# A change to a kernel

A Trainium2 kernel in Tile. Each change is traced through the code before it is run; then its result is given, and at the end why.

## The inputs

From the reference program:

~~~python
kernel_name = 'mk_xattn_seq_d1_seqx_r2_da25b8'
~~~

The reference program's inputs, by name, type and shape:

~~~text
x: float32 [4, 2048, 512]
ctx_1024: float32 [4, 77, 512]
mask_BxSxS2_bk1: bool [4, 2048, 77]
L0_xattn_wq: float32 [512, 512]
L0_xattn_wk: float32 [512, 512]
L0_xattn_wv: float32 [512, 512]
L0_xattn_wo: float32 [512, 512]
L0_xattn_gamma: float32 [512]
L0_xattn_beta: float32 [512]
~~~

## The kernel

This version passes the check below.

~~~python
import contextlib
from contextlib import ExitStack
import concourse.bass as bass
import concourse.tile as tile
from concourse import mybir
from concourse._compat import with_exitstack
F32 = mybir.dt.float32
F32R = mybir.dt.float32r
BF16 = mybir.dt.bfloat16
U8 = mybir.dt.uint8
AF = mybir.ActivationFunctionType
ALU = mybir.AluOpType
AX = mybir.AxisListType
PSUM = bass.MemoryType.PSUM
P = 128
D = 512
H = 16
HD = 32
NK = 77
TAIL_K = 19
NK2 = NK + TAIL_K
NP = H // 2
PW = 160
GH = 4
NG = H // GH
KW = 4 * NK + D
HEADS = [GH * g + j for j in range(GH) for g in range(NG)]
NC_D = D // P
BLK = 256
GRP = 2 * BLK
PLACES = []
for b in range(4):
    cuts = sorted({0, NK - TAIL_K, NK} | ({48} if b < 3 else set()) | {k for k in range(NK) if (b * NK + k) % P == 0})
    for k0, k1 in zip(cuts, cuts[1:]):
        PLACES += [(b, k0, k1, a) for a in ((None,) if k0 < NK - TAIL_K else (0, 1))]
MASKED = -3.38e38
EPS = 1.0e-5
WARM = 9
SR = 64
NPB = 3
KSCALE = 1.0 / HD**0.5
LAST = 56
ORDER = """
E l0 l2 R1 R0 R3 C2 C0 C1 C3 g5 A0 A1 A3 A2 H2 p i3 g4 i2 S0 I2 j2 S1 T0.1 e0.1 T0.2 H0 T0.0 j3 e0.0 T1.0 T0.3 e0.2
T1.1 Q4 T1.2 e0.3 F0 T1.3 I0 e1.2 r0 n0 S2 q4 e1.0 S3 T2.3 T2.0 Q7 N Y0 x1 Q5 i5 F1 e1.1 F3 R2 e1.3 j5 i4 t0 T2.2 r1
F2 n1 e2.2 g6 T3.3 T3.0 T3.2 T2.1 j4 t1 P0.3s P0.2s P0.0s P0.5s e3.3 Q6 q6 G0 q7 B0 B2 e2.0 G3 G1 D0 e2.1 q5 e3.2 T3.1
P0.9s e2.3 r2 e3.1 e3.0 i6 G2 g7 P0.10s P0.11s S4 T4.3 e4.3 P0.7s T4.2 P0.8s i7 e4.2 B1 r3 Z1.s T4.0 e4.0 n2 T4.1 t2
Z0.s Q10 P0.4s n3 t3 P0.6s D2 P0.1s Z3.s S6 T6.2 T6.0 j6 D1 T6.3 P1.3s q10 T6.1 e4.1 r4 P1.0s P1.5s Q9 q9 e6.0 S5 T5.2
T5.0 e6.1 P1.2s P1.1s P1.8s j7 Q14 Z16.s P1.6s n4 t4 S7 Z2.s T7.3 e5.2 e6.3 e6.2 e7.3 T7.0 e7.0 T7.2 T5.3 T5.1 r6
P1.11s T7.1 e7.1 e7.2 q14 P1.10s P1.9s P1.7s P1.4s Q8 q8 Q11 q11 r7 Q13 n6 t6 e5.3 e5.1 e5.0 S9 T9.0 n7 T9.3 t7 r5 n5
V1 a1.1 a1.0 b1.0 x0 g8 i8 j8 g9 b1.1 T9.1 V0 a0.1 T9.2 Z8.s b0.1 x3 Z15.s O2 L1 i9 x2 S8 P3.6s P3.2s P3.8s j9 t5 e9.1
a0.0 b0.0 e9.2 e9.0 +2 T8.3 e8.3 T8.1 e8.1 =24.8 T8.0 e8.0 s2 T8.2 O3 +3 s3 q13 v1 P3.10s Z14.s P3.0s O0 P3.7s P3.9s
P3.1s Z4.s P3.5s e9.3 S10 T10.2 +0 Y1 Z13.s P3.4s x4 T10.3 e8.2 P3.11s P2.7s P2.8s P3.3s T10.1 e10.3 r9 k3 e10.1 T10.0
e10.0 e10.2 r8 n8 f3 P2.5s P2.6s n9 )3 Z5.s P2.4s O1 +1 Q15 q15 s1 t8 Q12 q12 S11 T11.2 T11.1 e11.2 T11.3 e11.3 k2 V3
S12 a3.0 a3.1 s0 v0 k0 P2.1s P2.9s f2 r10 n10 t9 P2.10s P2.3s P2.11s P2.0s P2.2s g11 b3.0 T12.2 Z9.s w3 e11.1 e12.2
i11 j11 b3.1 Z11.s x7 f0 P4.0s P4.1s P4.9s P4.5s P4.8s g10 x5 P4.3s Q18 T12.1 q18 T12.0 T12.3 e12.3 T11.0 e11.0 P4.6s
x6 P4.4s O7 +7 S13 t10 s7 r11 n11 T13.2 T13.3 V2 a2.0 T13.0 P4.11s T13.1 P4.10s P4.7s P4.2s a2.1 b2.1 t11 P5.5s )2 k1
f1 Q19 O6 P5.3s P5.2s P5.10s P5.4s e12.0 S14 T14.1 T14.3 e12.1 r12 n12 T14.0 T14.2 b2.0 +6 s6 P5.9s w2 g12 e13.2 P5.0s
i10 j10 q19 P5.6s P5.8s t12 Q17 q17 Q16 )0 e13.0 e13.3 e14.2 e13.1 r13 n13 v3 )1 S15 T15.2 T15.3 e14.3 P5.11s P5.7s
=16.8 V4 a4.0 L2 P5.1s T15.0 q16 g13 w0 T15.1 t13 P6.9s O5 +5 e14.1 e14.0 r14 x8 S16 s5 k6 f6 T16.0 T16.1 T16.3 w1 n14
T16.2 t14 O4 P6.2s P6.0s P6.3s Q21 q21 i12 e15.2 a4.1 k7 f7 j12 )7 +4 b4.0 b4.1 x11 P6.7s P6.10s Q22 q22 e15.0 e15.1
i13 e15.3 e16.3 e16.1 P6.8s r15 n15 e16.2 S17 T17.2 g14 P6.6s V5 a5.0 a5.1 e17.2 T17.1 T17.0 T17.3 x9 P6.5s s4 t15
P7.2s P6.1s P6.4s b5.0 P7.10s S18 T18.3 P6.11s e16.0 r16 O9 +9 T18.2 Q20 T18.0 q20 O8 +8 P7.1s s9 v2 e17.0 k5 s8 P7.6s
)6 j13 n16 t16 T18.1 e17.1 e18.2 e18.3 e17.3 r17 f5 v4 k9 n17 P7.5s w6 g15 P7.7s P7.9s Z6.s P7.0s )5 P7.11s f9 )9 S19
T19.3 T19.0 T19.2 Q23 q23 Q25 q25 V6 T19.1 t17 b5.1 S20 T20.2 T20.3 e18.0 e18.1 r18 P7.4s T20.0 w7 n18 k8 e19.0 i14
O11 a6.1 b6.1 T20.1 a6.0 b6.0 e19.3 x10 P7.8s P7.3s t18 O10 w9 P8.5s P8.2s P8.9s +11 P8.1s w5 e19.1 e19.2 r19 P8.0s
s11 +10 k4 n19 e20.3 s10 v5 e20.1 S21 T21.1 P8.11s x13 x12 f8 )8 P8.6s P8.3s P8.10s V7 a7.1 e20.0 a7.0 t19 Z7.s P8.8s
P9.4s T21.2 P9.2s Q24 q24 b7.0 P9.10s e21.1 i15 P9.9s Z10.s P9.5s e20.2 P8.7s P8.4s w8 T21.0 T21.3 j14 O12 P9.6s S22
T22.0 +12 T22.3 k10 k11 r20 n20 T22.2 T22.1 P9.0s O13 +13 P9.7s P9.11s e22.0 g17 s13 e21.2 e22.1 e21.0 P9.8s Z12.s
e21.3 P9.3s s12 v6 j15 b7.1 e22.2 Q26 x14 q26 t20 Q27 q27 r21 n21 S23 T23.3 T23.0 T23.1 g16 P9.1s e22.3 r22 V8 a8.1
b8.1 k13 e23.0 x15 a8.0 f4 t21 e23.3 e23.1 T23.2 e23.2 S24 T24.2 e24.2 T24.1 )4 b8.0 Q29 i17 n22 T24.3 f10 i16 )10 q29
T24.0 t22 f13 )13 e24.0 O14 +14 r23 e24.1 s14 S25 T25.0 T25.3 e25.3 n23 j16 T25.1 x16 O16 +16 e25.1 O15 +15 t23 s15 v7
O17 S26 T26.3 j17 e24.3 k15 T26.0 T25.2 P10.8s P10.4s r24 n24 V9 P10.7s P10.2s T26.1 k14 P10.0s w10 P10.6s P10.5s w13
P10.9s x17 P10.11s w4 +17 P10.1s P10.10s a9.1 b9.1 P10.3s e26.3 P11.5s s17 a9.0 e25.2 e25.0 T26.2 P11.3s P11.8s P11.7s
P11.1s P11.4s s16 v8 e26.0 k17 b9.0 f15 x19 P11.10s P11.2s Q28 q28 Q31 q31 g18 r25 n25 t24 P11.11s k12 g19 f17 k16 f16
)15 Q30 e26.1 q30 S27 T27.2 T27.3 T27.1 e27.2 V10 T27.0 e27.0 x18 e26.2 a10.1 t25 S28 T28.1 T28.2 f11 )11 r26 n26
P11.6s T28.0 P11.0s )17 P11.9s T28.3 w15 O19 +19 a10.0 b10.0 t26 P12.8s P12.0s P12.9s P12.3s w11 Q33 e27.3 P12.2s
P12.5s e28.1 e27.1 r27 f14 n27 b10.1 i19 i18 P12.7s O18 +18 s18 S29 T29.0 s19 v9 e28.2 w17 V11 a11.1 a11.0 T29.3 e28.3
b11.0 x23 P12.10s e28.0 k18 j18 t27 P12.4s x20 T29.2 e29.2 P12.1s O20 +20 O21 P13.8s P12.11s P13.5s P13.1s P12.6s
T29.1 P13.3s e29.1 e29.3 )14 w14 P13.2s s20 S30 j19 )16 T30.1 b11.1 T30.0 r28 n28 T30.3 e29.0 r29 e30.1 e30.0 k19
T30.2 e30.2 Q35 q35 Q32 q32 t28 S31 T31.1 T31.3 e31.3 T31.0 P13.0s q33 P13.9s x21 +21 w16 f18 n29 t29 T31.2 Q34 g20
P13.7s f19 )19 f12 e30.3 =40.8 q34 s21 O23 +23 )12 i20 j20 e31.2 =32.8 V12 a12.1 b12.1 a12.0 S32 T32.0 e32.0 T32.3 g21
P13.4s Q37 v10 k21 r30 n30 P13.11s P13.6s q37 T32.2 T32.1 P13.10s b12.0 x24 w19 O22 x22 +22 e31.0 s22 P14.1s e31.1 r31
s23 t30 S33 P14.2s T33.3 T33.0 P14.5s x25 P14.6s e32.3 k20 V13 w12 P14.0s a13.0 a13.1 e32.1 )18 g22 P14.11s P14.3s
e33.0 i21 x26 P14.7s f21 P14.9s n31 t31 f20 )20 P14.8s O25 T33.2 +25 O24 P14.4s P14.10s e33.2 e32.2 T33.1 e33.1 +24
P15.10s S34 T34.0 T34.2 e34.2 )21 s25 r32 T34.3 s24 Q39 q39 b13.1 e34.3 e33.3 P15.6s P15.7s j21 n32 v12 k24 w20 v11
k25 k23 T34.1 e34.1 e34.0 Q36 t32 r33 q36 b13.0 Q38 q38 w21 P15.2s P15.1s P15.8s P15.5s P15.4s P15.11s P15.0s S35
T35.2 T35.1 T35.0 P15.9s x27 P15.3s k22 V14 a14.1 a14.0 g23 n33 t33 P16.4s P16.7s f24 S36 T36.2 T36.1 P16.10s P16.8s
T36.3 r34 b14.1 f25 T36.0 e35.2 e35.0 e36.1 T35.3 )24 w24 P16.2s )25 n34 t34 O27 +27 P16.11s P16.6s w18 Q40 q40 O26
+26 S37 T37.2 T37.1 x29 T37.0 b14.0 P16.0s P16.9s f22 )22 e35.1 i22 e35.3 f23 )23 i23 r35 n35 j22 s27 V15 s26 v13 t35
T37.3 w22 P16.1s e36.0 x28 e37.1 e36.3 e36.2 P16.3s Q43 q43 e37.2 e37.0 a15.1 e37.3 r36 O29 k26 S38 T38.2 T38.0 T38.3
T38.1 e38.1 e38.0 P16.5s P17.1s P17.2s P17.6s O28 +29 +28 s28 s29 P17.7s g24 n36 r37 t36 j23 b15.1 a15.0 b15.0 v14
P17.0s f26 Q41 q41 n37 e38.2 P17.10s P17.8s P17.4s k27 w23 x31 k28 Q42 q42 S39 T39.2 P17.5s w25 T39.1 T39.3 e38.3 f27
k29 i24 P17.11s V16 a16.0 t37 j24 e39.3 r38 b16.0 n38 x30 P17.3s P17.9s S40 T40.3 T40.1 T39.0 e40.3 e39.1 P18.10s
P18.11s P18.8s P18.3s x32 P18.2s )26 P18.1s P18.6s P18.9s x33 O30 +30 s30 T40.0 O31 +31 t38 Q47 T40.2 a16.1 e39.0
e39.2 r39 n39 f28 s31 v15 b16.1 e40.2 e40.0 f29 )29 )28 S41 T41.3 e40.1 e41.3 T41.2 t39 V17 g25 T41.0 a17.1 T41.1
e41.2 L3 P18.4s P18.7s Q45 r40 w26 P18.5s b17.1 P18.0s P19.6s g27 n40 w28 P19.8s q47 Q44 q44 k31 f31 k30 f30 a17.0 i25
j25 S42 T42.1 P19.0s P19.1s P19.7s O33 e41.1 e41.0 )27 T42.0 T42.2 T42.3 e42.3 b17.0 O32 r41 +33 e42.0 s33 t40 S43 +32
e42.2 P19.9s P19.10s T43.2 P19.3s x34 w29 T43.0 P19.11s P19.2s T43.3 g26 x35 P19.5s P19.4s e42.1 T43.1 r42 n41 n42 s32
v16 t41 e43.3 V18 a18.0 a18.1 Q46 Q50 )31 =48.8 e43.1 e43.0 q46 q45 P20.5s i27 j27 P20.3s S44 P20.1s P20.9s x38 w27
q50 b18.0 P20.10s P20.7s T44.1 T44.0 x37 w31 T44.2 t42 O34 k33 T44.3 f33 e43.2 i26 k32 e44.0 e44.1 S45 T45.0 r43
P20.2s P20.6s T45.1 e45.1 P20.4s e44.2 T45.3 e45.3 +34 s34 Q48 O35 b18.1 q48 +35 s35 T45.2 e44.3 j26 r44 n43 t43 )30
f32 v17 n44 e45.2 )33 k35 P20.11s w30 Q51 V19 e45.0 P20.0s k34 a19.1 S46 T46.3 T46.2 T46.0 e46.0 P20.8s P21.9s e46.2
e46.3 )32 T46.1 e46.1 Q49 b19.1 f34 )34 r45 t44 f35 )35 S47 T47.1 T47.0 e47.1 =56.8 P21.0s n45 q49 O36 x36 g29 i29
a19.0 +36 q51 T47.2 T47.3 r46 n46 j29 O37 +37 s37 b19.0 P21.7s P21.3s P21.6s t45 s36 P21.4s e47.3 e47.2 e47.0 S48
T48.2 T48.1 w34 x39 P21.11s g28 P21.1s r47 P21.8s V20 a20.0 b20.0 P21.2s e48.2 v18 w33 k37 P21.5s n47 P21.10s x40
P22.5s P22.1s f37 )37 k36 e48.1 w32 P22.0s P22.3s O39 +39 T48.3 s39 O38 T48.0 +38 s38 v19 t47 P22.6s P22.10s Q54 q54
P22.4s f36 )36 a20.1 e48.0 i28 j28 t46 k39 f39 )39 S49 V21 x41 P22.9s w37 P22.2s P22.11s e48.3 P23.5a a21.1 b20.1
P23.2s k38 f38 T49.0 r48 n48 w36 P23.11a T49.1 e49.1 e49.0 P22.8s Q53 T49.3 e49.3 b21.1 q53 T49.2 e49.2 a21.0 g30
P22.7s O40 P23.6s +40 S50 x43 T50.2 T50.0 e50.0 P23.3s T50.3 e50.3 s40 b21.0 O41 +41 s41 v20 )38 g31 P23.9s x42 T50.1
e50.1 r49 P23.10s n49 e50.2 k40 f40 )40 k41 P23.1s P23.4s t48 x45 Q52 q52 P23.8s P23.7s Q55 q55 S51 T51.3 e51.3 T51.1
T51.2 r50 n50 V22 a22.0 a22.1 P23.0a i31 j31 t49 e51.1 P24.10a S52 T52.0 T52.2 e51.2 e52.2 T52.1 T52.3 b22.0 f41 )41
O43 +43 T51.0 w40 w38 P24.2s P24.9a P24.1a P24.0s P24.11s t50 b22.1 e51.0 e52.3 e52.0 P24.6s O42 r51 n51 P24.7s s43
+42 w39 P24.4s S53 T53.0 s42 v21 T53.3 e53.0 P24.3a x44 i30 V23 a23.0 j30 P24.5s t51 P25.6s P25.4s w35 P24.8s T53.2
T53.1 e52.1 e53.1 r52 n52 b23.0 k43 f43 e53.3 k42 x47 P25.2s P25.8s Q59 O45 +45 s45 q59 x49 S54 T54.0 P25.0s T54.2
P25.9s P25.5s e53.2 e54.0 e54.2 T54.3 )43 P25.3g w43 P25.1s O44 +44 s44 x46 a23.1 v22 Q58 t52 f42 S55 T55.3 r53 n53
k44 k45 T55.1 e54.3 T54.1 e54.1 T55.2 e55.2 P25.10a q58 T55.0 P25.7a Q56 Q57 V24 a24.0 e55.1 t53 q57 q56 S56 b23.1 O47
)42 f44 )44 T56.0 T56.2 x58 w42 a24.1 b24.1 w44 r54 T56.1 T56.3 +47 b24.0 s47 P26.5s P25.11s P26.3s P26.4g e55.3 e56.0
f45 )45 P26.8g P26.6g P26.1s O46 e55.0 r55 +46 s46 n54 t54 O49 +49 x59 P26.0s x61 P26.7g S57 T57.1 T57.0 e56.1 T57.2
x48 e56.3 w45 e56.2 r56 v23 k46 P26.11s P26.10g T57.3 V25 P26.9a P26.2a w41 x57 x63 x53 e57.0 n55 t55 P27.5s S58
P27.6s T58.2 a25.0 e57.3 e57.2 e57.1 n56 P27.9s P27.8g T58.0 a25.1 e58.0 f46 P27.1g )46 Q60 k47 P27.0s w46 x50 x60 q60
b25.0 P27.11g r57 n57 T58.3 T58.1 e58.1 e58.2 t56 e58.3 Q62 S59 T59.3 s49 T59.1 T59.2 q62 P27.10g x62 e59.3 P27.4a O48
+48 r58 s48 b25.1 f47 P27.3g T59.0 P27.2g t57 P27.7a Q61 q61 )47 w47 e59.2 Q63 q63 v24 k48 k49 V26 a26.0 b26.0 n58
P28.4g x52 P28.0s S60 T60.3 T60.1 P28.10g x51 x55 P28.5s P28.1s T60.2 f49 P28.6g P28.3g P28.2g e59.0 e59.1 r59 n59 f48
P28.7g a26.1 b26.1 P28.11a T60.0 t58 O50 +50 V27 e60.1 e60.2 e60.3 P28.8s S61 T61.3 T61.0 T61.2 )49 e60.0 t59 O51 +51
T61.1 P28.9a a27.1 r60 s51 e61.3 b27.1 e61.2 s50 O52 P29.8s P29.5s S62 T62.1 T62.0 P29.9s e61.0 T62.3 P29.10s P29.11a
e61.1 r61 P29.2s a27.0 P29.6s P29.4g P29.3g P29.7g +52 b27.0 O53 +53 P29.0g n60 t60 P29.1g x56 e62.0 x54 v25 k51 T62.2
e62.3 k50 w49 e62.1 V28 a28.1 a28.0 n61 t61 P30.8s f51 )48 w48 P30.5g P30.3g f50 S63 T63.1 T63.2 T63.3 T63.0 b28.1
e62.2 e63.1 P30.2a r62 n62 )51 P30.6s P30.0s P30.4s P30.1s b28.0 P30.9s P30.11s P30.10s O55 O54 V29 +54 s53 +55 s52
v26 t62 P30.7s U62.11s U62.5g e63.0 e63.3 a29.1 b29.1 U62.0s U62.6s e63.2 a29.0 h63.1 h63.0 m63.0 m63.1 U62.7s k52
b29.0 O57 &57 ~57 U62.3s U62.9s U62.2s O56 s55 s54 U62.10a t63 U63.1s U63.2s y57 U63.4s O59 &59 V30 a30.0 a30.1 f52
v27 ~59 U63.8g &56 s56 y56 U62.8a U63.0s U63.7g U62.4a U63.3g U63.6g b30.0 b30.1 U62.1s U63.10g U63.9a k54 U63.5s
U63.11s O58 &58 s58 y58 u56 u59 y59 )52 w52 u58 O61 &61 z59 u57 z57 z58 w57 O60 k55 f55 k53 w59 &60 z56 ~61 y61 W62
c62 d62 f54 u61 z61 )55 W63 X63 w51 w56 w58 )54 w54 ~60 y60 u60 )50 c63 d63 f53 z60 w60 w55 w61 w50 O62 &62 s62 u62
y62 O63 s63 )53 w53 z62 w62 u63 y63 z63 w63
"""
ALONE = {int(w[1:]) for w in ORDER.split() if w[0] in "u@"}
SLOTS = {
    "mm": (
        "5012367450123456702315467023614372546310642574032165070153462705627345064723517024635120462314507614"
        "2304312567025341025430167234501453701274301560147325614530716354027146325410637250463421573064213075"
        "1320764137601264710267045312604123576201746217450632471427635142367052065732410637247652043102653706"
        "2534705632015436205461720302176203651724631250467315462753406127034207364512063742103747063217453162"
        "7405361276524134527106345610273260715627341073426501375064"
    ),
    "q": "1010101010101010",
    "xth": "10101010101010101",
    "xtl": "10101010101010101",
    "xtf": "010101010101010110101010101010",
    "PT": "10100101010101010101010101010101011",
    "B": "0101011010101010101010101010101010",
    "AH": "1001010101010101010101010101010101",
    "AL": "1001010101010101010101010101010101",
    "o": "765401234567215640520163527645132045173620154730264705316407215",
    "nm": "0120120121021021021021021021021021021021021021021021021021021021",
    "sum": "0120120121021021021021021021021021021021021021021021021021021021",
    "ri": "0120120120102102102102102102102102102102102102102102102102102102",
    "st": "012012012012012012012012012012012012012012012012012012012012",
    "mv": "0120120120120102102102102102",
    "rn": "0120121020120120120120120120",
    "mb": "0101",
    "m8": "0000",
}
@with_exitstack
def xattn_layernorm(
    ctx: ExitStack,
    tc: tile.TileContext,
    x: bass.AP,
    xT: bass.AP,
    xT0: bass.AP,
    kin: bass.AP,
    mask: bass.AP,
    wq: bass.AP,
    wv: bass.AP,
    wo: bass.AP,
    gamma: bass.AP,
    beta: bass.AP,
    out: bass.AP,
):
    nc = tc.nc
    NB = mask.shape[0]
    TPB = mask.shape[2]
    NT = NB * TPB
    NBLK = NT // 2
    ctx.enter_context(tc.manual_schedule())
    const = ctx.enter_context(tc.tile_pool(name="const", bufs=1))
    sb = ctx.enter_context(tc.tile_pool(name="sb", bufs=1))
    tiny = ctx.enter_context(tc.tile_pool(name="tiny", bufs=1))
    ps = ctx.enter_context(tc.tile_pool(name="ps", bufs=1, space=PSUM))
    slots = {tag: iter(places) for tag, places in SLOTS.items()}
    def buf(shape, dtype, tag, name):
        pool = tiny if shape[-1] <= H else sb
        return pool.tile(shape, dtype, tag=tag + next(slots[tag]), name=name)
    def once(held, key, shape, dtype, tag):
        if key not in held:
            held[key] = buf(shape, dtype, tag, f"{tag}_{key}")
        return held[key]
    def bank(name):
        return ps.tile([P, 512], F32, tag="mm" + next(slots["mm"]), name=name)
    const.tile([P, 96], F32, name="pad")
    wqh = const.tile([P, NC_D, D], F32R, name="wqh")
    wql = const.tile([P, NC_D, D], F32R, name="wql")
    woh = const.tile([P, NC_D, D], F32R, name="woh")
    wol = const.tile([P, NC_D, D], F32R, name="wol")
    kct = const.tile([P, NG, NB, NK2], F32, name="kct")
    vsb = const.tile([NK2, NB, 2, D // 2], F32, name="vsb")
    gam = const.tile([P, D], F32, name="gam")
    bet = const.tile([P, D], F32, name="bet")
    small = const.tile([P, 128], F32, name="small")
    ident = const.tile([P, D // 2], F32, name="ident")
    ident = ident[:, :P]
    mhalf, mneg, gates, eps = small[:, 0:2], small[:, 2:4], small[:, 4:5], small[:, 6:8]
    pbuf = [const.tile([P, NP, PW], F32, name=f"pbuf{i}") for i in range(NPB)]
    stage_a = buf([P, 2 * NC_D * D], F32, "PT", name="stage_a")
    stage_b = buf([P, 2, NC_D, D], F32, "PT", name="stage_b")
    wq_f = buf([P, NC_D, D], F32, "B", name="wq_f")
    kin_f = stage_a[:, : NC_D * KW].rearrange("p (c w) -> p c w", c=NC_D)
    ctx_h = buf([P, NC_D, NB * NK2], F32R, "B", name="ctx_h")
    wvh = [buf([P, D], F32R, "o", name=f"wvh{c}") for c in range(NC_D)]
    wv2 = [buf([P, 2, D], F32R, t, name=f"wvl{t}") for t in ("AH", "AL")]
    wvl = [wv2[c // 2][:, c % 2] for c in range(NC_D)]
    ctx_2 = [buf([P, 2, NB * NK2], F32R, t, name=f"ctx_l{t}") for t in ("AH", "AL")]
    ctx_s = [[ctx_h[:, c, : NB * NK], ctx_2[c // 2][:, c % 2, : NB * NK]] for c in range(NC_D)]
    def wview(w, c):
        return w[c * P : (c + 1) * P, :]
    def split(hi, lo, src):
        nc.scalar.copy(hi, src)
        nc.vector.tensor_tensor(lo, src, hi.bitcast(F32), ALU.subtract)
    def keys_of(h):
        return slice(TAIL_K, NK2) if h % 2 == 0 else slice(0, NK)
    fx, xh, xl, qd, qp, pts, m8s, mbs = {}, {}, {}, {}, {}, {}, {}, {}
    scs, nmax, sums, bts, ahs, als, pas = {}, {}, {}, {}, {}, {}, {}
    od, pos, mvs, rns, vd, ris, parts = {}, {}, {}, {}, {}, {}, {}
    ends, tmps = {}, {}
    pe_words = [w for w in ORDER.split() if w[0] in "HBQSVWXO"]
    def load_xT(g, c):
        fx[g, c] = buf([P, 2, GRP], F32, "xtf", name=f"xtf_{g}_{c}")
        nc.sync.dma_start(fx[g, c], xT[g, :, c : c + 2])
    def cast_xT(g, c):
        nc.scalar.copy(once(xh, g, [P, NC_D, GRP], F32R, "xth")[:, c : c + 2], fx[g, c])
    def split_xT(g, c):
        l = once(xl, g, [P, NC_D, GRP], F32R, "xtl")
        return nc.gpsimd.tensor_tensor(l[:, c : c + 2], fx.pop((g, c)), xh[g][:, c : c + 2].bitcast(F32), ALU.subtract)
    def q_rows(pq, m, g, rs):
        n = 0
        for c in range(NC_D):
            for w, r in ((wqh, xh), (wqh, xl), (wql, xh)):
                nc.tensor.matmul(pq, w[:, c, m * P : (m + 1) * P], r[g][:, c, rs], start=(n == 0), stop=(n == 11))
                n += 1
    def q_visit(g, m):
        pq = qp[g, m] = bank(f"pq_{g}_{m}")
        if g:
            q_rows(pq, m, g, slice(0, GRP))
        else:
            for i in range(2):
                q_rows(pq[:, i * BLK : (i + 1) * BLK], m + i, 0, slice(BLK, GRP))
    def q_evac(g, m):
        pq = qp.pop((g, m))
        if g:
            nc.vector.tensor_copy(once(qd, g, [P, NG, GRP], F32, "q")[:, m, :], pq)
        else:
            nc.vector.tensor_copy(qd[0][:, m : m + 2, BLK:], pq.rearrange("p (m r) -> p m r", m=2))
    def keys_part(pks, c):
        terms = ((woh, 0), (woh, 1), (wol, 0))
        steps = [(n, m) for n in range(3) for m in range(NG)] if c == 0 else [(n, m) for m in range(NG) for n in range(3)]
        for n, m in steps:
            w, i = terms[n]
            nc.tensor.matmul(
                pks[m][:, : NB * NK],
                w[:, c, m * P : (m + 1) * P],
                ctx_s[c][i],
                start=(c == 0 and n == 0),
                stop=(c == NC_D - 1 and n == 2),
            )
    def keys_evac(m, eng):
        pk = pks[m][:, : NB * NK].rearrange("p (b k) -> p b k", b=NB)
        for dst, src in ((kct[:, m, :, TAIL_K:], pk), (kct[:, m, :, :TAIL_K], pk[:, :, NK - TAIL_K :])):
            if eng is nc.scalar:
                eng.activation(dst, src, AF.Copy, scale=KSCALE)
            else:
                eng.tensor_scalar(dst, src, KSCALE, None, ALU.mult)
    def value_zeros():
        for a, z0 in ((0, 64), (1, 32), (1, 64)):
            nc.gpsimd.memset(vsb[z0 : z0 + 32, :, a], 0.0)
    def values(g):
        pv = vd[g] = bank(f"pv_{g}")
        rows = slice(g * P, min(g * P + P, NB * NK))
        n = 0
        for c in range(NC_D):
            for i, v in ((0, wvh), (0, wvl), (1, wvh)):
                nc.tensor.matmul(pv[: rows.stop - rows.start], ctx_s[c][i][:, rows], v[c], start=(n == 0), stop=(n == 11))
                n += 1
    def values_evac(g, eng):
        rows = min(P, NB * NK - g * P)
        vr = vd[g, 1] = buf([P, D], F32, "o", name=f"v_{g}")
        if eng is nc.scalar:
            eng.copy(vr[:rows], vd.pop(g)[:rows])
        else:
            eng.tensor_copy(vr[:rows], vd.pop(g)[:rows])
    def place(n, queue):
        b, k0, k1, cols = PLACES[n]
        g, r0 = divmod(b * NK + k0, P)
        src = vd[g, 1][r0 : r0 + k1 - k0].rearrange("p (a d) -> p a d", a=2)
        a = slice(0, 2) if cols is None else slice(cols, cols + 1)
        z0 = k0 + TAIL_K if cols == 1 else k0
        queue.dma_start(vsb[z0 : z0 + k1 - k0, b, a], src[:, a])
    def load_wv(c):
        nc.sync.dma_start(stage_b[:, 0, c], wview(wv, c))
    def cast_wv(c):
        nc.gpsimd.dma_start(wvh[c], wview(wv, c))
    def gate():
        nc.gpsimd.tensor_copy(gates, wq_f[:, NC_D - 1, D - 1 :])
    def split_wv(c):
        return nc.vector.tensor_tensor(wvl[c], stage_b[:, 0, c], wvh[c].bitcast(F32), ALU.subtract)
    def load_wo(c):
        nc.sync.dma_start(stage_b[:, 1, c], wview(wo, c))
    def cast_wo():
        nc.gpsimd.dma_start(woh, wo.rearrange("(c p) e -> p c e", p=P))
    def load_affine(i):
        nc.sync.dma_start((gam, bet)[i], (gamma, beta)[i].to_broadcast((P, D)))
    def split_wo(c):
        return nc.vector.tensor_tensor(wol[:, c], stage_b[:, 1, c], woh[:, c].bitcast(F32), ALU.subtract)
    def idents():
        nc.gpsimd.memset(ident, 0.0)
        nc.gpsimd.affine_select(ident, ident, [[-1, P]], ALU.not_equal, 1.0, base=0, channel_multiplier=1)
    def load_mask(b):
        m8s[b] = buf([P, TPB, NK2], U8, "m8", f"m8_{b}")
        nc.sync.dma_start(m8s[b], mask[b])
    def mask_bias(t, n, eng=None):
        b, t0 = divmod(t, TPB)
        ts = slice(t0, t0 + n)
        mb = once(mbs, b, [P, TPB, NK2], BF16, "mb")
        if eng is nc.scalar:
            eng.activation(mb[:, ts], m8s[b][:, ts], AF.Copy, scale=MASKED)
        else:
            return (nc.gpsimd if b else nc.vector).tensor_scalar(mb[:, ts], m8s[b][:, ts], MASKED, None, ALU.mult)
    def wait_for(later, earlier, reason):
        info = mybir.DependencyInfo(mybir.DependencyClass.Sync, mybir.DependencyReason.DATA)
        tc.add_manual_dep(later.ins, earlier.ins.name, info, reason=reason)
    def early_waits(mm, t):
        after = pe_words[pe_words.index(f"S{t}") + 1]
        for part in parts[int(after[1:])] if after[0] == "V" else ():
            wait_for(mm, part, "values' product waits ahead of the scores")
    def scores(t):
        qs, first = qd[t // 4], True
        rs = slice((t % 4) * P, (t % 4) * P + P)
        sc = scs[t] = [bank(f"sc_{t}_{j}") for j in range(GH)]
        for g in range(NG):
            for r0 in range(0, P, SR):
                for j in range(GH):
                    q = slice(HD * j, HD * (j + 1))
                    mm = nc.tensor.matmul(
                        sc[j][r0 : r0 + SR, g * NK : (g + 1) * NK],
                        qs[q, g, rs.start + r0 : rs.start + r0 + SR],
                        kct[q, g, t // TPB, keys_of(j)],
                        start=True,
                        stop=True,
                    )
                    if first:
                        early_waits(mm, t)
                    first = False
    def maxima(t, lo, hi):
        pb = pbuf[t % NPB]
        mb = mbs[t // TPB]
        nm = once(nmax, t, [P, H], F32, "nm")
        for h in HEADS[lo:hi]:
            g, j = divmod(h, GH)
            nc.vector.tensor_tensor_reduce(
                pb[:, h // 2, (h % 2) * NK : (h % 2 + 1) * NK],
                scs[t][j][:, g * NK : (g + 1) * NK],
                mb[:, t % TPB, keys_of(h)],
                -1.0,
                3.0e38,
                ALU.add,
                ALU.min,
                accum_out=nm[:, h : h + 1],
            )
    def exps(t, lo, hi):
        pb = pbuf[t % NPB]
        sm = once(sums, t, [P, H], F32, "sum")
        for h in HEADS[lo:hi]:
            nc.scalar.activation(
                pb[:, h // 2, (h % 2) * NK : (h % 2 + 1) * NK],
                pb[:, h // 2, (h % 2) * NK : (h % 2 + 1) * NK],
                AF.Exp,
                bias=nmax[t][:, h : h + 1],
                scale=-1.0,
                accum_out=sm[:, h : h + 1],
            )
    def recip(t):
        nc.vector.reciprocal(once(ris, t, [P, H], F32, "ri"), sums[t])
    def normalise(t):
        pv = pbuf[t % NPB][:, :, : 2 * NK].rearrange("p q (a k) -> p q a k", a=2)
        rv = ris[t].rearrange("p (q a) -> p q a", a=2)[:, :, :, None]
        return nc.gpsimd.tensor_tensor(pv, pv, rv.to_broadcast((P, NP, 2, NK)), ALU.mult)
    def half_view(ap, r):
        return ap.rearrange("p (g r a) -> p g r a", r=2, a=2)[:, :, r]
    def recip_half(t, r):
        nc.vector.reciprocal(half_view(once(ris, t, [P, H], F32, "ri"), r), half_view(sums[t], r))
    def normalise_half(t, r):
        pv = pbuf[t % NPB].rearrange("p (g r) w -> p g r w", r=2)[:, :, r, : 2 * NK]
        pv = pv.rearrange("p g (a k) -> p g a k", a=2)
        rv = half_view(ris[t], r)[:, :, :, None]
        nc.gpsimd.tensor_tensor(pv, pv, rv.to_broadcast((P, NG, 2, NK)), ALU.mult)
    def transp(t):
        b, tt = divmod(t, 2)
        bt = once(bts, b, [P, 5, 2 * NP * 32], F32, "B")
        if b < NBLK - 1:
            bt = bt.rearrange("p c (q t r) -> p c q t r", q=NP, t=2)[:, :, :, tt, :]
        else:
            bt = bt.rearrange("p c (t q r) -> p c q t r", q=NP, t=2)[:, :, :, tt, :]
        nc.vector.transpose(
            bt.rearrange("p c q r -> p q c r"),
            pbuf[t % NPB].rearrange("p q (c r) -> p q c r", c=5),
        )
    def regroup_part(b, n, queue, cols=slice(0, 2 * NP * 32)):
        pt = once(pts, b, [P, 4, 2, 2 * NP * 32], F32, "PT")
        c, i = divmod(n, 4)
        bt = bts[b][32 * i : 32 * i + 32, :, cols]
        src = bt[:, 2:3].to_broadcast((32, 2, cols.stop - cols.start)) if c == 2 else bt[:, c : c + 4 : 3]
        parts.setdefault(b, []).append(queue.dma_start(pt[32 * c : 32 * c + 32, i, :, cols], src))
    def regroup_tile(t, n, queue):
        tt = t % 2
        regroup_part(t // 2, n, queue, slice(tt * NP * 32, (tt + 1) * NP * 32))
    def av(b):
        pt = pts[b].rearrange("p i a (q t r) -> p i a q t r", q=NP, t=2)
        for i in range(2):
            pas[b, i] = bank(f"pa_{b}_{i}")
        for g in range(NG):
            for j in range(GH):
                h = g * GH + j
                nc.tensor.matmul(
                    pas[b, g // 2][HD * j : HD * (j + 1), (g % 2) * BLK : (g % 2 + 1) * BLK],
                    vsb[:, 2 * b // TPB, h % 2, HD * (h // 2) : HD * (h // 2 + 1)],
                    pt[:NK2, :, h % 2, h // 2].rearrange("p i t r -> p t i r"),
                    start=True,
                    stop=True,
                )
    def av_tile(t):
        b, tt = divmod(t, 2)
        pt = pts[b].rearrange("p i a (t q r) -> p i a t q r", q=NP, t=2)
        pas[b, tt] = bank(f"pa_{b}_{tt}")
        for g in range(NG):
            for j in range(GH):
                h = g * GH + j
                nc.tensor.matmul(
                    pas[b, tt][HD * j : HD * (j + 1), g * P : (g + 1) * P],
                    vsb[:, t // TPB, h % 2, HD * (h // 2) : HD * (h // 2 + 1)],
                    pt[:NK2, :, h % 2, tt, h // 2],
                    start=True,
                    stop=True,
                )
    def at_part(a, b, i, by_tile):
        if by_tile:
            return a[:, :, i * P : (i + 1) * P], pas[b, i].rearrange("p (m r) -> p m r", m=NG)
        return a[:, 2 * i : 2 * i + 2], pas[b, i].rearrange("p (m r) -> p m r", m=2)
    def av_hi(b, i, by_tile=False):
        nc.scalar.copy(*at_part(once(ahs, b, [P, NG, BLK], F32R, "AH"), b, i, by_tile))
    def av_lo(b, i, by_tile=False):
        l, pv = at_part(once(als, b, [P, NG, BLK], F32R, "AL"), b, i, by_tile)
        nc.vector.tensor_tensor(l, pv, at_part(ahs[b], b, i, by_tile)[0].bitcast(F32), ALU.subtract)
    def load_x(t):
        if t < LAST:
            od[t] = buf([P, D], F32, "o", name=f"o_{t}")
        else:
            od[t] = once(ends, t // 4, [P, 4, D], F32, "xth" if t < LAST + 4 else "xtl")[:, t % 4]
        nc.sync.dma_start(od[t], x[t * P : (t + 1) * P, :])
    def resid(t):
        pos[t] = bank(f"po_{t}")
        nc.tensor.matmul(pos[t], ident, od[t], start=True, stop=False)
    def o_proj(t):
        b, tt = divmod(t, 2)
        rs = slice(tt * P, tt * P + P)
        ah, al = ahs[b], als[b]
        first = t not in pos
        if first:
            pos[t] = bank(f"po_{t}")
        for c in range(NC_D):
            for n, (a, w) in enumerate(((ah, woh), (ah, wol), (al, woh))):
                nc.tensor.matmul(
                    pos[t],
                    a[:, c, rs],
                    w[:, c, :],
                    start=(first and c == 0 and n == 0),
                    stop=(c == NC_D - 1 and n == 2),
                )
    def residual(t):
        nc.vector.tensor_tensor(od[t], pos.pop(t), od[t], ALU.add)
    def residual_psum(t):
        nc.vector.tensor_tensor(pos[t], pos[t], od[t], ALU.add)
    def hold(t):
        nc.scalar.copy(once(tmps, t // 2, [P, 2, D], F32, "xtf")[:, t % 2], pos.pop(t))
    def residual_late(t):
        nc.gpsimd.tensor_tensor(od[t], tmps[t // 2][:, t % 2], od[t], ALU.add)
    def moments(t):
        b, tt = divmod(t, 2)
        st = buf([P, 6], F32, "st", name=f"st_{t}")
        nc.vector.bn_stats(st, od[t])
        nc.vector.bn_aggr(once(mvs, b, [P, 2, 2], F32, "mv")[:, tt, :], st)
    def rsqrt(b):
        rn = rns[b] = buf([P, 2, 2], F32, "rn", name=f"rn_{b}")
        mv = mvs[b]
        nc.gpsimd.tensor_tensor(rn[:, 0, :], mv[:, :, 1], eps, ALU.add)
        nc.gpsimd.tensor_tensor(rn[:, 0, :], rn[:, 0, :], mhalf, ALU.pow)
        nc.gpsimd.tensor_tensor(rn[:, 1, :], mv[:, :, 0], rn[:, 0, :], ALU.mult)
        nc.gpsimd.tensor_tensor(rn[:, 1, :], rn[:, 1, :], mneg, ALU.mult)
    def scale(t):
        o = od[t]
        tt = t % 2
        rn = rns[t // 2]
        nc.scalar.activation(o, o, AF.Identity, bias=rn[:, 1, tt : tt + 1], scale=rn[:, 0, tt : tt + 1])
    def gain(t):
        return nc.gpsimd.tensor_tensor(od[t], od[t], gam, ALU.mult)
    def shift(t):
        return nc.gpsimd.tensor_tensor(od[t], od[t], bet, ALU.add)
    def store(t):
        nc.sync.dma_start(out[t * P : (t + 1) * P, :], od.pop(t))
    def moments_one(t):
        st = buf([P, 6], F32, "st", name=f"st_{t}")
        nc.vector.bn_stats(st, pos.get(t, od[t]))
        mvs[t, 1] = tiny.tile([P, 4], F32, tag="mvt", bufs=len(ALONE), name=f"mvt_{t}")
        nc.vector.bn_aggr(mvs[t, 1][:, :2], st)
    def moments_act(t):
        mv = mvs[t, 1] = tiny.tile([P, 4], F32, tag="mvt", bufs=len(ALONE), name=f"mvt_{t}")
        nc.scalar.activation(od[t], pos[t], AF.Identity, scale=1.0 / D, accum_out=mv[:, 0:1])
        nc.scalar.activation(mv[:, 3:4], mv[:, 0:1], AF.Identity, scale=-(D**-0.5))
        nc.scalar.activation(od[t], pos[t], AF.Square, bias=mv[:, 3:4], scale=D**-0.5, accum_out=mv[:, 1:2])
    def rsqrt_one(t):
        mv = mvs[t, 1]
        nc.gpsimd.tensor_tensor(mv[:, 2:3], mv[:, 1:2], eps[:, :1], ALU.add)
        nc.gpsimd.tensor_tensor(mv[:, 2:3], mv[:, 2:3], mhalf[:, :1], ALU.pow)
    def recip_one(t):
        nc.vector.reciprocal(mvs[t, 1][:, 2:3], mvs[t, 1][:, 2:3])
    def shift_one(t):
        mv = mvs[t, 1]
        nc.gpsimd.tensor_scalar(mv[:, 3:4], mv[:, 0:1], mv[:, 2:3], -1.0, ALU.mult, ALU.mult)
    def scale_one(t):
        mv = mvs[t, 1]
        nc.scalar.activation(od[t], pos.pop(t, od[t]), AF.Identity, bias=mv[:, 3:4], scale=mv[:, 2:3])
    def centre(t):
        v = pos.get(t, od[t])
        nc.vector.scalar_tensor_tensor(v, v, mvs[t, 1][:, 0:1], gam, ALU.subtract, ALU.mult)
    def finish(t):
        nc.vector.scalar_tensor_tensor(od[t], pos.pop(t, od[t]), mvs[t, 1][:, 2:3], bet, ALU.mult, ALU.add)
    nc.gpsimd.memset(mhalf, -0.5)
    nc.gpsimd.memset(mneg, -1.0)
    nc.gpsimd.memset(eps, EPS)
    for pb in pbuf:
        nc.gpsimd.memset(pb[:, :, 2 * NK :], 0.0)
    pw = bank("pw")
    one = nc.const_aps.tensor(1.0, (P, 512), BF16)
    for i in range(WARM):
        nc.tensor.matmul(pw, one[:, :P], one, start=True, stop=True)
    for c in range(0, NC_D, 2):
        fx[0, c] = buf([P, 2, GRP], F32, "xtf", name=f"xtf_0_{c}")
    xh[0] = buf([P, NC_D, GRP], F32R, "xth", name="xth_0")
    xl[0] = buf([P, NC_D, GRP], F32R, "xtl", name="xtl_0")
    qd[0] = buf([P, NG, GRP], F32, "q", name="q_0")
    x0h, x0l = xh[0][:, :, :BLK], xl[0][:, :, :BLK]
    f0 = {c: fx[0, c].rearrange("p c r -> p (c r)").rearrange("p (h c r) -> p h c r", h=2, c=2) for c in (0, 2)}
    for c in range(NC_D):
        nc.sync.dma_start(kin_f[:, c], kin[:, c])
    for c in range(0, NC_D, 2):
        nc.sync.dma_start(f0[c][:, 0], xT0[0, :, c : c + 2])
        nc.sync.dma_start(wq_f[:, c], wview(wq, c))
        nc.sync.dma_start(wq_f[:, c + 1], wview(wq, c + 1))
    load_mask(0)
    for c in range(0, NC_D, 2):
        nc.sync.dma_start(f0[c][:, 1], xT0[1, :, c : c + 2])
    value_zeros()
    pks = [bank(f"pk_{m}") for m in range(NG)]
    for c in range(NC_D):
        ctx_f, wk_f = kin_f[:, c, : NB * NK], kin_f[:, c, NB * NK :]
        if c == 0:
            nc.vector.tensor_copy(ctx_s[c][0], ctx_f)
            nc.scalar.copy(woh[:, c], wk_f)
            nc.vector.tensor_tensor(ctx_s[c][1], ctx_f, ctx_s[c][0].bitcast(F32), ALU.subtract)
            nc.vector.tensor_tensor(wol[:, c], wk_f, woh[:, c].bitcast(F32), ALU.subtract)
        else:
            split(ctx_s[c][0], ctx_s[c][1], ctx_f)
            split(woh[:, c], wol[:, c], wk_f)
        keys_part(pks, c)
    pq0 = [bank(f"pq_0_{m}") for m in range(NG)]
    for c in range(NC_D):
        split(x0h[:, c], x0l[:, c], f0[c // 2 * 2][:, 0, c % 2])
        split(wqh[:, c], wql[:, c], wq_f[:, c])
        for m in range(NG):
            for n, (w, r) in enumerate(((wqh, x0h), (wqh, x0l), (wql, x0h))):
                nc.tensor.matmul(
                    pq0[m][:, :BLK],
                    w[:, c, m * P : (m + 1) * P],
                    r[:, c, :],
                    start=(c == 0 and n == 0),
                    stop=(c == NC_D - 1 and n == 2),
                )
    for m in range(0, NG, 2):
        keys_evac(m, nc.scalar)
        keys_evac(m + 1, nc.vector)
    for c in range(0, NC_D, 2):
        split(xh[0][:, c : c + 2, BLK:], xl[0][:, c : c + 2, BLK:], f0[c][:, 1])
    mask_bias(0, TPB)
    for m in range(0, NG, 2):
        nc.scalar.copy(qd[0][:, m, :BLK], pq0[m][:, :BLK])
        nc.vector.tensor_copy(qd[0][:, m + 1, :BLK], pq0[m + 1][:, :BLK])
    for c in range(0, NC_D, 2):
        fx[1, c] = stage_a[:, c * GRP : (c + 2) * GRP].rearrange("p (c r) -> p c r", c=2)
    q4, by = H // 4, {"s": nc.sync, "a": nc.scalar, "g": nc.gpsimd}
    ops = {
        "H": lambda k, part: q_visit(0, k), "I": lambda k, part: q_evac(0, k),
        "E": lambda k, part: gate(), "A": lambda k, part: load_wv(k), "C": lambda k, part: cast_wv(k),
        "F": lambda k, part: split_wv(k), "B": lambda k, part: values(k), "D": lambda k, part: values_evac(k, nc.vector),
        "o": lambda k, part: values_evac(k, nc.scalar),
        "R": lambda k, part: load_wo(k), "p": lambda k, part: cast_wo(), "G": lambda k, part: split_wo(k),
        "Y": lambda k, part: load_affine(k), "N": lambda k, part: idents(),
        "L": lambda k, part: load_mask(k), "M": mask_bias, "=": lambda k, part: mask_bias(k, part, nc.scalar),
        "l": lambda k, part: nc.sync.dma_start(fx[1, k], xT[1, :, k : k + 2]),
        "g": lambda k, part: load_xT(k // 2, k % 2 * 2),
        "i": lambda k, part: cast_xT(k // 2, k % 2 * 2), "j": lambda k, part: split_xT(k // 2, k % 2 * 2),
        "Q": lambda k, part: q_visit(*divmod(k, 4)), "q": lambda k, part: q_evac(*divmod(k, 4)),
        "S": lambda k, part: scores(k), "T": lambda k, part: maxima(k, q4 * part, q4 * part + q4),
        "e": lambda k, part: exps(k, q4 * part, q4 * part + q4), "r": lambda k, part: recip(k),
        "n": lambda k, part: normalise(k), "h": recip_half, "m": normalise_half, "t": lambda k, part: transp(k),
        "V": lambda k, part: av(k), "W": lambda k, part: av_tile(k), "a": av_hi, "b": av_lo,
        "c": lambda k, part: av_hi(k // 2, k % 2, True), "d": lambda k, part: av_lo(k // 2, k % 2, True),
        "x": lambda k, part: load_x(k), "X": lambda k, part: resid(k), "O": lambda k, part: o_proj(k),
        "+": lambda k, part: residual(k), "&": lambda k, part: residual_psum(k),
        "~": lambda k, part: moments_act(k), "s": lambda k, part: (moments_one if k in ALONE else moments)(k),
        "v": lambda k, part: rsqrt(k), "k": lambda k, part: scale(k), "f": lambda k, part: gain(k), ")": lambda k, part: shift(k),
        "u": lambda k, part: rsqrt_one(k), "y": lambda k, part: centre(k), "z": lambda k, part: finish(k),
        "w": lambda k, part: store(k), "*": lambda k, part: hold(k), "#": lambda k, part: residual_late(k),
        "$": lambda k, part: recip_one(k),
        "@": lambda k, part: (rsqrt_one(k), recip_one(k), shift_one(k)), "%": lambda k, part: scale_one(k),
    }
    shared = None
    for word in ORDER.split():
        op, (k, part) = word[0], (word[1:] + ".").split(".")[:2]
        if op in "PU":
            (regroup_part if op == "P" else regroup_tile)(int(k), int(part[:-1]), by[part[-1]])
        elif op == "Z":
            place(int(k), by[part])
        else:
            ins = ops[op](int(k or 0), int(part or 0))
            if op in "FG":
                shared = ins
            elif shared and op in "jnf)":
                wait_for(ins, shared, "VectorE's pass over two tiles of SBUF is begun ahead of GpSimd's")
                shared = None
def kernel(
    x,
    ctx_1024,
    mask_BxSxS2_bk1,
    L0_xattn_wq,
    L0_xattn_wk,
    L0_xattn_wv,
    L0_xattn_wo,
    L0_xattn_gamma,
    L0_xattn_beta,
):
    import numpy as np
    import concourse.bacc as bacc
    from concourse.bass_utils import run_bass_kernel_spmd
    x = np.asarray(x)
    c = np.asarray(ctx_1024)
    mk = np.asarray(mask_BxSxS2_bk1)
    B, S, Dm = x.shape
    NKc = c.shape[1]
    N = B * S
    xf = np.ascontiguousarray(x.reshape(N, Dm))
    arrays = {
        "x": xf,
        "xT": np.ascontiguousarray(xf.reshape(N // GRP, GRP, Dm // P, P).transpose(0, 3, 2, 1)),
        "xT0": np.ascontiguousarray(xf[:GRP].reshape(2, BLK, Dm // P, P).transpose(0, 3, 2, 1)),
        "kin": np.ascontiguousarray(
            np.concatenate(
                [
                    c.reshape(B * NK, Dm // P, P).transpose(2, 1, 0),
                    np.asarray(L0_xattn_wk).reshape(Dm // P, P, Dm).transpose(1, 0, 2),
                ],
                2,
            )
        ),
        "mask": np.ascontiguousarray(
            np.concatenate([mk[..., NK - TAIL_K :], mk], 2).reshape(B, S // P, P, NK2).transpose(0, 2, 1, 3)
        ),
        "wq": np.ascontiguousarray(L0_xattn_wq),
        "wv": np.ascontiguousarray(np.asarray(L0_xattn_wv).reshape(Dm, NP, 2, HD).transpose(0, 2, 1, 3).reshape(Dm, Dm)),
        "wo": np.ascontiguousarray(L0_xattn_wo),
        "gamma": np.ascontiguousarray(L0_xattn_gamma).reshape(1, Dm),
        "beta": np.ascontiguousarray(L0_xattn_beta).reshape(1, Dm),
    }
    nc = bacc.Bacc("TRN2", target_bir_lowering=False, num_devices=1, dynamic_dma_scratch_size=8192)
    args = [
        nc.dram_tensor(n, a.shape, mybir.dt.from_np(a.dtype), kind="ExternalInput").ap() for n, a in arrays.items()
    ]
    o = nc.dram_tensor("out", (N, Dm), F32, kind="ExternalOutput").ap()
    with tile.TileContext(nc, schedule_with_timeline_sim=True) as tc:
        xattn_layernorm(tc, *args, o)
    r = run_bass_kernel_spmd(nc, [arrays], core_ids=[0])
    return r.results[0]["out"].reshape(B, S, Dm)
~~~

## The check

Each version is built for the chip and then run in the instruction-level simulator with its race detector on. The run must end, and the outputs must be finite and agree with the reference within bounds. A version can fail by a data race, a semaphore race, a deadlock, NaN or inf, wrong values, a read of memory that it has not written, or a refusal by the build. The simulator fills memory that was never written with NaN and refuses most reads of bytes that still belong to an earlier tile. Tile gives a tile its slot at its first write; tiles of one tag take their slots in the order in which the code first writes them, while other ready work may be reordered; a deadlock over slots is found when the kernel is built.

## Change 1, to the kernel above

~~~diff
--- before.py
+++ after.py
@@ -40,6 +40,7 @@
 NPB = 3
 KSCALE = 1.0 / HD**0.5
 LAST = 56
+FUSED = range(4, 24)
 ORDER = """
 E l0 l2 R1 R0 R3 C2 C0 C1 C3 g5 A0 A1 A3 A2 H2 p i3 g4 i2 S0 I2 j2 S1 T0.1 e0.1 T0.2 H0 T0.0 j3 e0.0 T1.0 T0.3 e0.2
 T1.1 Q4 T1.2 e0.3 F0 T1.3 I0 e1.2 r0 n0 S2 q4 e1.0 S3 T2.3 T2.0 Q7 N Y0 x1 Q5 i5 F1 e1.1 F3 R2 e1.3 j5 i4 t0 T2.2 r1
@@ -209,7 +210,7 @@
     small = const.tile([P, 128], F32, name="small")
     ident = const.tile([P, D // 2], F32, name="ident")
     ident = ident[:, :P]
-    mhalf, mneg, gates, eps = small[:, 0:2], small[:, 2:4], small[:, 4:5], small[:, 6:8]
+    gates = small[:, 4:5]
     pbuf = [const.tile([P, NP, PW], F32, name=f"pbuf{i}") for i in range(NPB)]
     stage_a = buf([P, 2 * NC_D * D], F32, "PT", name="stage_a")
     stage_b = buf([P, 2, NC_D, D], F32, "PT", name="stage_b")
@@ -500,18 +501,27 @@
     def rsqrt(b):
         rn = rns[b] = buf([P, 2, 2], F32, "rn", name=f"rn_{b}")
         mv = mvs[b]
-        nc.gpsimd.tensor_tensor(rn[:, 0, :], mv[:, :, 1], eps, ALU.add)
-        nc.gpsimd.tensor_tensor(rn[:, 0, :], rn[:, 0, :], mhalf, ALU.pow)
-        nc.gpsimd.tensor_tensor(rn[:, 1, :], mv[:, :, 0], rn[:, 0, :], ALU.mult)
-        nc.gpsimd.tensor_tensor(rn[:, 1, :], rn[:, 1, :], mneg, ALU.mult)
+        nc.gpsimd.tensor_scalar(rn[:, 0, :], mv[:, :, 1], EPS, -0.5, ALU.add, ALU.pow)
+        if b not in FUSED:
+            nc.gpsimd.scalar_tensor_tensor(rn[:, 1, :], mv[:, :, 0], -1.0, rn[:, 0, :], ALU.mult, ALU.mult)
+    def fused(t):
+        return t // 2 in FUSED
     def scale(t):
+        if fused(t):
+            return
         o = od[t]
         tt = t % 2
         rn = rns[t // 2]
         nc.scalar.activation(o, o, AF.Identity, bias=rn[:, 1, tt : tt + 1], scale=rn[:, 0, tt : tt + 1])
     def gain(t):
+        if fused(t):
+            mean = mvs[t // 2][:, t % 2, 0:1]
+            return nc.gpsimd.scalar_tensor_tensor(od[t], od[t], mean, gam, ALU.subtract, ALU.mult)
         return nc.gpsimd.tensor_tensor(od[t], od[t], gam, ALU.mult)
     def shift(t):
+        if fused(t):
+            rstd = rns[t // 2][:, 0, t % 2 : t % 2 + 1]
+            return nc.gpsimd.scalar_tensor_tensor(od[t], od[t], rstd, bet, ALU.mult, ALU.add)
         return nc.gpsimd.tensor_tensor(od[t], od[t], bet, ALU.add)
     def store(t):
         nc.sync.dma_start(out[t * P : (t + 1) * P, :], od.pop(t))
@@ -527,8 +537,7 @@
         nc.scalar.activation(od[t], pos[t], AF.Square, bias=mv[:, 3:4], scale=D**-0.5, accum_out=mv[:, 1:2])
     def rsqrt_one(t):
         mv = mvs[t, 1]
-        nc.gpsimd.tensor_tensor(mv[:, 2:3], mv[:, 1:2], eps[:, :1], ALU.add)
-        nc.gpsimd.tensor_tensor(mv[:, 2:3], mv[:, 2:3], mhalf[:, :1], ALU.pow)
+        nc.gpsimd.tensor_scalar(mv[:, 2:3], mv[:, 1:2], EPS, -0.5, ALU.add, ALU.pow)
     def recip_one(t):
         nc.vector.reciprocal(mvs[t, 1][:, 2:3], mvs[t, 1][:, 2:3])
     def shift_one(t):
@@ -542,9 +551,6 @@
         nc.vector.scalar_tensor_tensor(v, v, mvs[t, 1][:, 0:1], gam, ALU.subtract, ALU.mult)
     def finish(t):
         nc.vector.scalar_tensor_tensor(od[t], pos.pop(t, od[t]), mvs[t, 1][:, 2:3], bet, ALU.mult, ALU.add)
-    nc.gpsimd.memset(mhalf, -0.5)
-    nc.gpsimd.memset(mneg, -1.0)
-    nc.gpsimd.memset(eps, EPS)
     for pb in pbuf:
         nc.gpsimd.memset(pb[:, :, 2 * NK :], 0.0)
     pw = bank("pw")
~~~

### Trace

1. The hunks in order.
 - `FUSED = range(4, 24)`: pairs 4 to 23, tiles 8 to 47.
 - `mhalf, mneg, eps` are dropped; `gates = small[:, 4:5]` stays.
 - `rsqrt(b)`: one GpSimd `tensor_scalar` writes `rn[:, 0, :]`; for pairs outside FUSED a `scalar_tensor_tensor` writes `rn[:, 1, :]`. Tags "rn" and "mv".
 - `scale(t)` returns early for fused tiles, so ScalarE no longer reads `rns`.
 - `gain(t)` now reads `mvs[t // 2]`; `shift(t)` now reads `rns[t // 2]`; both write `od[t]`.
 - `rsqrt_one(t)`: one `tensor_scalar` in place of two `tensor_tensor`.
 - Three memsets into `small` are removed.

2. Removed names. `mhalf`, `mneg` and `eps` were read only in `rsqrt` and `rsqrt_one`, and both were rewritten. `small` is now written only by `gate()` through `gates`, and nothing reads it. No read of unwritten bytes arises here.

3. Values. For pairs outside FUSED, `rn[:,0]` is (var + EPS)^-0.5 and `rn[:,1]` is (mean * -1) * rstd, as before. For a fused tile, `gain` gives (o - mean) * gam and `shift` gives that times rstd plus bet, which is algebraically the same layernorm. `mean` is `[P, 1]` at `mvs[b][:, t % 2, 0:1]`, the mean position that `bn_aggr` writes; `rstd` is `rn[:, 0, tt:tt+1]`. For fused pairs `rn[:, 1]` is unwritten, and its only reader, `scale`, returns first. The values are sound.

4. Operand legality. All new operands lie in SBUF: `od` of tiles 8 to 47 comes from tag "o", and `mvs` and `rns` are tiny SBUF tiles. The skill's ban on GpSimd touching PSUM is not met. The Trainium skill does not say whether GpSimd takes the scalar-tensor-tensor form. The printed `finish` and `centre` show the operand order on VectorE, and the new calls follow it. A refusal by the builder stays possible and cannot be settled from the code.

5. Returned instructions. The loop uses `ins` from "F", "G", "j", "n", "f" and ")" for `wait_for`; `gain` and `shift` still return an instruction in both branches. `scale` returning None is harmless, since "k" is in neither group.

6. Lifetime question: the last reader of `rn_b` used to be `scale` (word k), and that of `mv_b` used to be `rsqrt` (word v). For fused pairs they are now `shift` (word ")") and `gain` (word f). Does each come in ORDER ahead of the word that first writes the next tile in the same slot? Every place is its own tag, such as "rn2", in a pool with `bufs=1`, so the next tile waits for the release of the earlier one.

7. "rn" places. The string is "0120121020120120…". The order of v words in ORDER is v1, v0, v3, v2, v4, v5, v6, v7, v8, v9, v10, v12, v11, … So rn_4 takes 1, rn_5 takes 2, rn_6 takes 1, rn_7 takes 0, rn_8 takes 2.
 - rn_4 to rn_6 (place 1): `f9 )9` comes well before, `f8 )8` follows "v5 e20.1 S21 T21.1 P8.11s x13 x12", and v6 comes at "P9.3s s12 v6". This closes.
 - rn_2 to rn_7 (place 0): pair 2 is not fused; k5 and k4 precede v7. This closes.
 - rn_5 to rn_8 (place 2): pair 5 is tiles 10 and 11. `f10 i16 )10` is early enough. v8 stands at "s17 a9.0 … P11.4s s16 v8 e26.0 k17". `f11 )11` stands later, at "S28 T28.1 T28.2 f11 )11 r26". So v8 writes rn_8 into the place whose rn_5 is read by `shift(11)` afterwards.

8. Following that pair. `rsqrt(8)` and `shift(11)` are both `nc.gpsimd` instructions, and `tc.manual_schedule()` with ORDER puts v8 first on that queue. The skill's PSUM page describes the GpSimd queue as strict FIFO. rn_8's first write needs the release of rn_5, which depends on all its accessors, `shift(11)` among them; `shift(11)` is behind v8 on the same queue. That is a cycle. In the earlier version the last reader was `scale(11)`, word k11 at "k10 k11 r20 n20", long before v8, so there was none.

9. "mv" places, checked the same way. The string is "0120120120120102…". Pairs by first s word are 1, 0, 3, 2, 4, 5, 6, 7, 8, 9, 10, 11, …, giving mv_4 = 1, mv_5 = 2, mv_6 = 0, mv_7 = 1, mv_8 = 2, mv_9 = 0.
 - mv_4 to mv_7: f9 and f8 are ahead of s14. This closes.
 - mv_5 to mv_8: s17 writes mv_8 by `bn_aggr` on VectorE, at "+17 P10.1s … s17 a9.0", ahead of f11. `gain(11)` reads mv_5 after that. `gain(11)` on GpSimd stands behind v8, and v8 reads mv_8, which s17 and s16 must write. So s17 waits for f11, f11 stands behind v8, and v8 waits for s17: a second cycle, met slightly earlier than that of step 8.
 - mv_6 to mv_9: s18 stands at "O18 +18 s18", while f12 stands at "f19 )19 f12", after it. Its `gain(12)` follows v9 on GpSimd, and v9 reads mv_9: another cycle of the same kind.
 - mv_9 to mv_11 (both place 0): f18 and f19 stand ahead of s22. This closes.

10. Could reordering dissolve this? ORDER is the issue order under the manual schedule, and tiles of one tag get their place at first write in code order, so mv_8 comes after mv_5 in "mv2". `mvs` and `rns` are held by Python references keyed by pair, so `gain(11)` names the old mv_5, not mv_8; it cannot quietly take the new tile's bytes. The wait cannot be met. Whether f11 could move ahead of v8 rests on the scheduler, but `manual_schedule` is entered to fix that order.

11. Remaining places. `rsqrt_one` for tiles 56 to 62 reads `mv[:, 1:2]`, written by `moments_one` or `moments_act`, and writes `mv[:, 2:3]`, as before. Dropping the memsets and the ScalarE `scale` only removes dependencies. `od[t]` has `residual`, then `gain`, then `shift`, then `store` in word order for the tiles followed, with tracked dependencies. No race appears.

12. Weighing. Arithmetic and shapes hold. A builder refusal of the scalar-tensor-tensor form on GpSimd is possible but unsupported by the code. The certain fault is the longer life of `mv` and `rn`: mv_5 in place 2 must be free for s17 while `gain(11)` follows v8, and rn_5 repeats it at v8 against `)11`. The forecast is a slot deadlock found at the build.

Verdict before the run: it deadlocks (chance of passing: 4 in 100).

### Result

The version was refused by the build.

~~~text
AssertionError: tensor_scalar on nc.gpsimd: op0=add and op1=pow must each be one of bypass, add, subtract, mult, max, min, is_equal, is_gt, is_ge, is_le, is_lt, the Pool engine's TENSOR_SCALAR op set (neuron-cc: NCC_IXCG966 "Instruction engine check failed (Pool)"; a bit-vector op pair is a Vector-engine-only form there, NCC_IBIR766). not_equal and the bit-vector ops run on nc.vector.tensor_scalar; divide, pow, mod and abs_max on neither engine's tensor_scalar
  line 703, in kernel: xattn_layernorm(tc, *args, o)
  line 648, in xattn_layernorm: ins = ops[op](int(k or 0), int(part or 0))
  line 634, in <lambda>: "v": lambda k, part: rsqrt(k), "k": lambda k, part: scale(k), "f": lambda k, part: gain(k), ")": lambda k, part: shift(k),
  line 504, in rsqrt: nc.gpsimd.tensor_scalar(rn[:, 0, :], mv[:, :, 1], EPS, -0.5, ALU.add, ALU.pow)
~~~

## Why change 1 failed

Another version passed the same check. Against the failing version (the hunks that bear on the fault; 2 others are left out):

~~~diff
--- before.py
+++ after.py
@@ -501,27 +500,18 @@
     def rsqrt(b):
         rn = rns[b] = buf([P, 2, 2], F32, "rn", name=f"rn_{b}")
         mv = mvs[b]
-        nc.gpsimd.tensor_scalar(rn[:, 0, :], mv[:, :, 1], EPS, -0.5, ALU.add, ALU.pow)
-        if b not in FUSED:
-            nc.gpsimd.scalar_tensor_tensor(rn[:, 1, :], mv[:, :, 0], -1.0, rn[:, 0, :], ALU.mult, ALU.mult)
-    def fused(t):
-        return t // 2 in FUSED
+        nc.gpsimd.tensor_tensor(rn[:, 0, :], mv[:, :, 1], eps, ALU.add)
+        nc.gpsimd.tensor_tensor(rn[:, 0, :], rn[:, 0, :], mhalf, ALU.pow)
+        nc.gpsimd.tensor_tensor(rn[:, 1, :], mv[:, :, 0], rn[:, 0, :], ALU.mult)
+        nc.gpsimd.tensor_tensor(rn[:, 1, :], rn[:, 1, :], mneg, ALU.mult)
     def scale(t):
-        if fused(t):
-            return
         o = od[t]
         tt = t % 2
         rn = rns[t // 2]
         nc.scalar.activation(o, o, AF.Identity, bias=rn[:, 1, tt : tt + 1], scale=rn[:, 0, tt : tt + 1])
     def gain(t):
-        if fused(t):
-            mean = mvs[t // 2][:, t % 2, 0:1]
-            return nc.gpsimd.scalar_tensor_tensor(od[t], od[t], mean, gam, ALU.subtract, ALU.mult)
         return nc.gpsimd.tensor_tensor(od[t], od[t], gam, ALU.mult)
     def shift(t):
-        if fused(t):
-            rstd = rns[t // 2][:, 0, t % 2 : t % 2 + 1]
-            return nc.gpsimd.scalar_tensor_tensor(od[t], od[t], rstd, bet, ALU.mult, ALU.add)
         return nc.gpsimd.tensor_tensor(od[t], od[t], bet, ALU.add)
     def store(t):
         nc.sync.dma_start(out[t * P : (t + 1) * P, :], od.pop(t))
@@ -537,7 +527,8 @@
         nc.scalar.activation(od[t], pos[t], AF.Square, bias=mv[:, 3:4], scale=D**-0.5, accum_out=mv[:, 1:2])
     def rsqrt_one(t):
         mv = mvs[t, 1]
-        nc.gpsimd.tensor_scalar(mv[:, 2:3], mv[:, 1:2], EPS, -0.5, ALU.add, ALU.pow)
+        nc.gpsimd.tensor_tensor(mv[:, 2:3], mv[:, 1:2], eps[:, :1], ALU.add)
+        nc.gpsimd.tensor_tensor(mv[:, 2:3], mv[:, 2:3], mhalf[:, :1], ALU.pow)
     def recip_one(t):
         nc.vector.reciprocal(mvs[t, 1][:, 2:3], mvs[t, 1][:, 2:3])
     def shift_one(t):
@@ -551,6 +542,9 @@
         nc.vector.scalar_tensor_tensor(v, v, mvs[t, 1][:, 0:1], gam, ALU.subtract, ALU.mult)
     def finish(t):
         nc.vector.scalar_tensor_tensor(od[t], pos.pop(t, od[t]), mvs[t, 1][:, 2:3], bet, ALU.mult, ALU.add)
+    nc.gpsimd.memset(mhalf, -0.5)
+    nc.gpsimd.memset(mneg, -1.0)
+    nc.gpsimd.memset(eps, EPS)
     for pb in pbuf:
         nc.gpsimd.memset(pb[:, :, 2 * NK :], 0.0)
     pw = bank("pw")
~~~

The message states the deciding rule: on `nc.gpsimd`, both ops of a `tensor_scalar` must come from a listed set (bypass, add, subtract, mult, max, min and five comparisons, not_equal not among them). `pow` is not in it, and the message adds that `pow` is on neither engine's `tensor_scalar`.

The change rewrote `rsqrt` as `nc.gpsimd.tensor_scalar(rn[:, 0, :], mv[:, :, 1], EPS, -0.5, ALU.add, ALU.pow)`. The assertion fires while the kernel is being traced, at the first `v` word of `ORDER` (v1), ahead of s17 and v8. `rsqrt_one` holds the same pair of ops in `nc.gpsimd.tensor_scalar(mv[:, 2:3], mv[:, 1:2], EPS, -0.5, ALU.add, ALU.pow)`; the build stopped before reaching its `u` words (not run).

The repair restores two `tensor_tensor` calls, an add of `eps` and a `pow` with `mhalf`, in both functions, with the three memsets that fill `mhalf`, `mneg` and `eps`. `pow` stays on GpSimd, but as a tensor-tensor op, which the passing version shows the build accepts. That cures the refusal, since the refused form is gone.

On a chip. The build refuses this version, so no program exists and nothing reaches a chip.

The trace in hindsight. Step 4 went wrong. It said "All new operands lie in SBUF" and asked only whether GpSimd takes the scalar-tensor-tensor form; it never asked whether `tensor_scalar` on GpSimd takes `ALU.pow`. Step 2 followed only the removed names and did not ask about the ops of the rewritten lines. The printed code gave a hint: the old kernel filled the constant columns `mhalf` and `eps` of `small` to do the `pow` and the add by `tensor_tensor`, and no `tensor_scalar` in it uses `pow`. The exact op set stands only in the message.

Steps 7 to 9 found a second fault, likely real but not run, as the build stopped first. In `ORDER`, v8 does precede f11 and `)11`. Step 9's last bullet is wrong about a place: in the "mv" string mv_11 takes place 2, and it is mv_12 that follows mv_9 in place 0; f18 and f19 also precede s25 and s24, so that pair closes too. Step 11 miscounts as well: the `u` words run over tiles 56 to 63, not 56 to 62. The passing version lacks the fault: `gain` and `shift` there read neither `mvs` nor `rns`, and `scale(11)`, word k11, comes before v8. Step 12 ranked it first although a refusal at v1 comes earlier.

To carry over. When a change folds two `tensor_tensor` calls into one `tensor_scalar` on GpSimd, check each op against what that instruction accepts on that engine; `pow` is accepted there as a tensor-tensor op and refused as a `tensor_scalar` op.
